# A change to a kernel

A Trainium2 kernel in Tile. Each change is traced through the code before it is run; then its result is given, and at the end why.

## The inputs

From the reference program:

~~~python
kernel_name = 'mk_conv_attn_hybrid_d4_conv_nchw256_a631f3'
~~~

The reference program's inputs, by name, type and shape:

~~~text
x: float32 [2, 256, 32, 32]
L0_conv_Wq: float32 [256, 256]
L0_conv_bq: float32 [256]
L0_conv_Wk: float32 [256, 256]
L0_conv_bk: float32 [256]
L0_conv_Wv: float32 [256, 256]
L0_conv_bv: float32 [256]
L0_conv_Wo: float32 [256, 256]
L0_conv_bo: float32 [256]
L1_conv_gn_w: float32 [256]
L1_conv_gn_b: float32 [256]
L1_conv_w_in: float32 [1536, 256]
L1_conv_w_out: float32 [256, 512]
L1_conv_b_out: float32 [256]
L2_attn_w_qkv: float32 [768, 256]
L2_attn_b_qkv: float32 [768]
L2_attn_rel_pos: float32 [8, 127]
L2_attn_w_out: float32 [256, 256]
L2_attn_b_out: float32 [256]
L2_ffn_Wr: float32 [256, 8]
L2_ffn_br: float32 [8]
L2_ffn_ln_g: float32 [8, 256]
L2_ffn_ln_b: float32 [8, 256]
L2_ffn_W1: float32 [8, 256, 1024]
L2_ffn_b1: float32 [8, 1024]
L2_ffn_W2: float32 [8, 1024, 256]
L2_ffn_b2: float32 [8, 256]
L3_attn_Wt: float32 [256, 32]
L3_attn_Wx: float32 [256, 32]
L3_attn_bh: float32 [32]
L3_attn_Wa: float32 [32, 1]
L3_attn_ba: float32 [1]
L3_ffn_gate_w: float32 [256, 8]
L3_ffn_gate_b: float32 [8]
L3_ffn_W1: float32 [8, 256, 512]
L3_ffn_b1: float32 [8, 512]
L3_ffn_W2: float32 [8, 512, 256]
L3_ffn_b2: float32 [8, 256]
~~~

## The kernel

This version passes the check below. Parts that the changes do not touch are left out, as marked.

~~~python
from contextlib import ExitStack
import numpy as np
import concourse.bacc as bacc
import concourse.bass as bass
import concourse.tile as tile
from concourse import mybir
from concourse._compat import with_exitstack
from concourse.ap import dram_disjoint_views
from concourse.bass_utils import run_bass_kernel_spmd
from concourse.masks import make_identity
F32 = mybir.dt.float32
BF16 = mybir.dt.bfloat16
# ... lines 13 to 17 left out
PSUM = bass.MemoryType.PSUM
P = 128
B, C, N = 2, 256, 1024
T = B * N
NT = T // P
CC = C // P
CH = 512
NCH = T // CH
CHUNKS = NCH * (2 + 4)
WIN = 64
SHIFT = WIN // 2
E = 8
# ... lines 30 to 35 left out
def drain(steps):
    while True:
# ... lines 38 to 41 left out
class Steps:
    def __init__(self, steps):
        self.steps, self.done, self.value = steps, False, None
    def step(self):
        try:
            next(self.steps)
        except StopIteration as end:
            if not self.done:
                self.done, self.value = True, end.value
    def drain(self):
        while not self.done:
# ... lines 53 to 55 left out
class Stack:
    GUARDED = True
    def __init__(self, ctx, tc, ins, out):
        self.tc, self.nc, self.ins, self.out = tc, tc.nc, ins, out
        nc = self.nc
        self.const = ctx.enter_context(tc.tile_pool(name="const", bufs=1))
        self.small = ctx.enter_context(tc.tile_pool(name="small", bufs=4))
        self.ident = self.const.tile([P, P], F32, name="ident")
        make_identity(nc, self.ident)
# ... lines 65 to 82 left out
    def rsqrt(self, var, eps):
        nc = self.nc
        n = var.shape[1]
        every = self.small.tile([P, 4, n], F32, name="rs", tag=f"rs{n}")
# ... lines 87 to 96 left out
    def token_stats(self, mv, src):
        st = self.small.tile([P, 6], F32, name="ln_st")
        self.nc.vector.bn_stats(st, src)
        self.nc.vector.bn_aggr(mv, st)
    def normalise(self, dst, src, mv, eps, scalar=False):
        rs = self.rsqrt(mv[:, :, 1], eps)
        if scalar:
            shift = self.small.tile([P, src.shape[1]], F32, name="nm_shift")
            self.nc.vector.scalar_tensor_tensor(shift, mv[:, :, 0], -1.0, rs, ALU.mult, ALU.mult)
            for i in range(src.shape[1]):
                self.nc.scalar.activation(
                    dst[:, i, :], src[:, i, :], AF.Identity, bias=shift[:, i : i + 1], scale=rs[:, i : i + 1]
                )
            return rs
        for i in range(src.shape[1]):
            self.nc.vector.tensor_scalar(
                dst[:, i, :], src[:, i, :], mv[:, i, 0:1], rs[:, i : i + 1], ALU.subtract, ALU.mult
            )
        return rs
    def norm_again(self, u, var, rs, eps):
# ... lines 117 to 119 left out
        nc.vector.tensor_tensor(again, rs, rs, ALU.mult)
        nc.vector.tensor_tensor(again, again, var, ALU.mult)
        scale = self.rsqrt(again, eps)
        for i in range(n):
            nc.scalar.activation(u[:, i, :], u[:, i, :], AF.Copy, scale=scale[:, i : i + 1])
    def to_channels(self, dst, src, bank):
        nc = self.nc
        for c in range(CC):
            ps = bank(c)
            for k in range(4):
                nc.tensor.transpose(ps[:, k * P : (k + 1) * P], src[:, k, c * P : (c + 1) * P], self.ident)
            if c % 2:
                nc.scalar.copy(dst[:, c, :], ps)
            else:
                nc.vector.tensor_copy(dst[:, c, :], ps)
    def attention(self, chunks, pools):
        nc = self.nc
        p_t, p_o, p_r, sb = pools
        steps = [(c, j) for c in chunks for j in range(c["n"])]
# ... lines 139 to 141 left out
        def score(n):
# ... lines 143 to 145 left out
            for half in range(2):
                part = slice(64 * half, 64 * half + 64)
                nc.tensor.matmul(ps[part, 0, :], lhsT=ka[:, part], rhs=q[0:64, :], start=True, stop=True)
                nc.tensor.matmul(ps[part, 1, :], lhsT=kb[:, part], rhs=q[64:128, :], start=True, stop=True)
# ... lines 150 to 160 left out
        def accumulate(n):
# ... lines 162 to 165 left out
            for r, v in enumerate(c["v"](j)):
                for half in range(2):
                    part = slice(64 * half, 64 * half + 64)
                    nc.tensor.matmul(
                        c["po"][64 * r : 64 * r + 64, half, :], lhsT=v[part, :], rhs=e[part, r, :],
                        start=(j == 0), stop=(j == c["n"] - 1),
                    )
            if j == c["n"] - 1:
                o = sb.tile([P, 2, CH], F32, name="o", bufs=2)
                nc.scalar.copy(o[:, 0, :], c["po"][:, 0, :])
                nc.vector.tensor_copy(o[:, 1, :], c["po"][:, 1, :])
                c["po"] = o
        def divide(c):
# ... lines 179 to 186 left out
            nc.scalar.activation(total, ps, AF.Copy, accum_out=self.added[:, number : number + 1])
# ... lines 188 to 190 left out
            to = c["o"]()
            for half in (slice(0, CH // 2), slice(CH // 2, CH)):
                nc.vector.reciprocal(den[:, half], total[:, half])
                nc.vector.tensor_tensor(to[:, half], o[:, 0, half], den[:, half], ALU.mult)
            nc.gpsimd.tensor_tensor(inverses, inverses, den, ALU.add)
        todo = {}
        later = lambda at, *fs: todo.setdefault(at, []).extend(fs)
        at = 0
        for i, c in enumerate(chunks):
            c["at"] = at
            at += c["n"]
            c["number"] = i
            later(at + 2, lambda c=c: divide(c))
            later(at + c.get("lag", 4), c["finish"])
            for k, extras in c.get("extras", {}).items():
                later(c["at"] + k, *extras)
            if i + 1 < len(chunks):
# ... lines 208 to 214 stand in the diff
                scored += 1
# ... lines 216 to 222 stand in the diff
        sb = ctx.enter_context(self.tc.tile_pool(name="att_sb", bufs=2, side="right"))
        return pool("p_t", 2), pool("p_o", 1), pool("p_r", 2), sb
    def verdict(self):
        nc = self.nc
        tl = lambda name, shape: self.small.tile(shape, F32, name=f"vd_{name}")
        n = self.extremes.shape[1]
        with self.tc.tile_pool(name="vd_ps", bufs=1, space=PSUM) as psum:
            ps = psum.tile([1, n, P], F32, name="ps_vd")
            for r in range(n):
                nc.tensor.transpose(ps[:, r, :], self.extremes[:, r : r + 1], self.ident)
            most = tl("most", [1, n])
            nc.vector.tensor_reduce(most, ps, AX.X, ALU.max)
        ok = tl("ok", [1, n + 1])
        for r, limit in enumerate((2.0**60, 2.0**40, 2.0**40, -(2.0**-60), 20.0)):
# ... lines 237 to 249 left out
    def front(self, xT, weights, tokens, done):
        tc, nc = self.tc, self.nc
        HID = 512
        PAIRS = 4
        with ExitStack() as ctx:
            first = ExitStack()
            pool = lambda on, name, **kw: on.enter_context(tc.tile_pool(name=name, **{"bufs": 1, **kw}))
# ... lines 257 to 260 left out
            w_in, w_out, gn_w, gn_b, b_out = weights()
            wo, bo = self.load(w, "wo", "(c p) o -> p c o", p=P), self.load(w, "bo")
            self.image(xT, 1)
# ... lines 264 to 266 left out
            with ExitStack() as start:
                self.project0(
                    pool(start, "l0_xn"), pool(start, "l0_ps", bufs=4, space=PSUM), xT,
# ... lines 270 to 274 left out
            def output0(t):
                for o in range(CC):
# ... lines 277 to 282 left out
                    x = xT[:, o, t * CH : (t + 1) * CH]
                    nc.vector.scalar_tensor_tensor(x, ps, bo[:, o : o + 1], x, ALU.add, ALU.add)
            def chunk0(t, o):
                def finish():
                    if o == CC - 1:
                        output0(t)
                    if (t, o) == (NCH - 1, CC - 1):
                        first.close()
                        tokens()
                        pools1.append(pool(ctx, "l1_late", side="right"))
                cols = slice(t * CH, (t + 1) * CH)
                return {
                    "prepare": lambda: None,
                    "n": 4 * NT,
                    "q": lambda: q0[:, o, cols],
# ... lines 298 to 301 left out
                    "o": lambda: q0[:, o, cols],
# ... lines 303 to 306 left out
            pools1 = [pool(ctx, "l1_early", side="right")]
            two = pool(ctx, "l1_two", bufs=2, side="right")
            whole = w1.tile([P, P], F32, name="whole")
            nc.gpsimd.memset(whole, 1.0 / C)
            xn, v, oT, q, k = {}, {}, {}, {}, {}
            def norm(b):
                mean, rs = self.group_norm(
                    w1, p_r, xT, b, lambda ps, rows: [
                        nc.tensor.matmul(
                            ps[:, o : o + 1], lhsT=whole, rhs=rows[:, c : c + 1],
                            start=(c == 0), stop=(c == CC - 1),
                        )
                        for o in range(CC) for c in range(CC)
                    ]
                )
                xn[b] = pools1[0].tile([P, CC, N], F32, name="xn")
                for c in range(CC):
                    nc.vector.tensor_scalar(
                        xn[b][:, c, :], xT[:, c, b * N : (b + 1) * N],
                        mean[:, c : c + 1], rs[:, c : c + 1], ALU.subtract, ALU.mult,
                    )
                    nc.vector.tensor_scalar(
                        xn[b][:, c, :], xn[b][:, c, :], gn_w[:, c : c + 1], gn_b[:, c : c + 1],
                        ALU.mult, ALU.add,
                    )
                v[b] = pools1[b].tile([P, N // P, HID], F32, name="v")
            def values(b, i):
                ps = bank()
                for c in range(CC):
                    nc.tensor.matmul(
                        ps, lhsT=xn[b][:, c, i * P : (i + 1) * P], rhs=w_in[:, c, 2 * HID :],
# ... lines 338 to 375 stand in the diff
                    return oT[b][:, pair, cols]
                cols = slice(t * CH, (t + 1) * CH)
# ... lines 378 to 384 stand in the diff
                    "v": lambda j: [v[b][:, j, (2 * pair + r) * 64 : (2 * pair + r + 1) * 64] for r in range(2)],
                    "o": goes_to,
# ... lines 387 to 396 stand in the diff
                        if step < c["n"]:
                            c.setdefault("extras", {}).setdefault(step, []).append(f)
                            break
                        step -= c["n"]
            self.attention(chunks, pools)
    def project0(self, pool, psum, xT, weights, to):
        nc = self.nc
        wq, wk, wv, bq, bk, bv = weights
        q, k, v = to
        group = pool.tile([P, P // 8, 8], F32, name="group")
        nc.gpsimd.memset(group, 1.0 / 8.0)
# ... lines 408 to 413 left out
            fill=0.0, base=7, channel_multiplier=-1,
        )
        group = group.rearrange("p a b -> p (a b)")
        xn = pool.tile([P, CC, T], F32, name="xn")
        def project(weight, o, t):
            ps = psum.tile([P, CH], F32, name="ps_qk", tag="ps_row")
            for c in range(CC):
                nc.tensor.matmul(
                    ps, lhsT=weight[:, c, o * P : (o + 1) * P], rhs=xn[:, c, t * CH : (t + 1) * CH],
                    start=(c == 0), stop=(c == CC - 1),
                )
# ... lines 425 to 432 stand in the diff
                )
                for at in range(b * N, (b + 1) * N, CH):
                    for c in range(CC):
                        nc.vector.tensor_scalar(
                            xn[:, c, at : at + CH], xT[:, c, at : at + CH],
                            mean[:, c : c + 1], rs[:, c : c + 1], ALU.subtract, ALU.mult,
                        )
            for o in range(CC):
                ps = project(wk, o, t)
                for r in range(2):
                    mine, other = (slice(64 * a, 64 * a + 64) for a in (r, 1 - r))
                    to = k[mine, 2 * o + r, cols]
                    if r:
                        nc.scalar.activation(to, ps[mine], AF.Identity, bias=bk[mine, o : o + 1])
                    else:
                        nc.vector.tensor_scalar(to, ps[mine], bk[mine, o : o + 1], None, ALU.add)
                    nc.sync.dma_start(out=k[other, 2 * o + r, cols], in_=to)
            for o in range(CC):
                nc.vector.tensor_scalar(q[:, o, cols], project(wq, o, t), bq[:, o : o + 1], 0.125, ALU.add, ALU.mult)
            for i in range(t * CH // P, (t + 1) * CH // P):
                ps = psum.tile([P, C], F32, name="ps_v", tag="ps_row")
                for c in range(CC):
                    nc.tensor.matmul(
                        ps, lhsT=xn[:, c, i * P : (i + 1) * P], rhs=wv[:, c, :],
# ... lines 457 to 462 left out
    def group_norm(self, pool, psum, xT, b, average):
        nc = self.nc
        st = pool.tile([P, CC, 2, 6], F32, name="gn_st")
        mv = pool.tile([P, CC, 2], F32, name="gn_mv")
        for c in range(CC):
            for k in range(2):
                at = b * N + k * CH
                nc.vector.bn_stats(st[:, c, k, :], xT[:, c, at : at + CH])
            nc.vector.bn_aggr(mv[:, c, :], st[:, c])
        mean, var = self.pool_stats(pool, psum, mv, average)
        return mean, self.rsqrt(var, 1e-5)
    def pool_stats(self, pool, psum, mv, average):
        nc = self.nc
        n = mv.shape[1]
        out = []
        d = pool.tile([P, n], F32, name="gs_d")
        for step in range(2):
            ps = psum.tile([P, n], F32, name="ps_gs", tag="ps_row")
            average(ps, mv[:, :, 0] if step == 0 else d)
            got = pool.tile([P, n], F32, name=f"gs_{step}")
            nc.vector.tensor_copy(got, ps)
            out.append(got)
            if step == 0:
                nc.vector.tensor_tensor(d, mv[:, :, 0], got, ALU.subtract)
                nc.vector.tensor_tensor(d, d, d, ALU.mult)
                nc.vector.tensor_tensor(d, d, mv[:, :, 1], ALU.add)
# ... lines 489 to 495 left out
    def window_attention(self, t, u, uT, weights, amid):
# ... lines 497 to 499 left out
        with ExitStack() as ctx:
            w = ctx.enter_context(tc.tile_pool(name="wa_w", bufs=1))
            sb = ctx.enter_context(tc.tile_pool(name="wa_sb", bufs=2))
            psum = lambda name, bufs: ctx.enter_context(tc.tile_pool(name=name, bufs=bufs, space=PSUM))
            p_mm, p_s, p_av = psum("wa_mm", 2), psum("wa_s", 1), psum("wa_av", 1)
            w_qkv, w_out, b_qk, b_v, b_out = weights
            ps = p_mm.tile([P, C], F32, name="ps_mm")
            for c in range(CC):
                nc.tensor.matmul(
                    ps, lhsT=b_v[:, c : c + 1].to_broadcast([P, P]), rhs=w_out[:, c, :],
                    start=(c == 0), stop=(c == CC - 1),
                )
            nc.vector.tensor_tensor(b_out, b_out, ps, ALU.add)
            for i in range(NT):
                nc.gpsimd.tensor_tensor(t[:, i, :], t[:, i, :], b_out, ALU.add)
# ... lines 515 to 533 left out
            def project(g, part):
                to, first, name = ((q, 0, "qh"), (k, CC, "kh"))[part]
                to[g] = sb.tile([P, CC, CH], F32, name=name)
                for o in range(CC):
                    ps = p_mm.tile([P, CH], F32, name="ps_mm")
                    at = (first + o) * P
                    for c in range(CC):
                        nc.tensor.matmul(
                            ps, lhsT=w_qkv[:, c, at : at + P], rhs=uT[:, c, g * CH : (g + 1) * CH],
                            start=(c == 0), stop=(c == CC - 1),
                        )
                    bias_of = b_qk[:, first + o : first + o + 1]
                    nc.scalar.activation(to[g][:, o, :], ps, AF.Identity, bias=bias_of)
            def value(g):
                for i in range(4 * g, 4 * g + 4):
                    v[i] = sb.tile([P, C], F32, name="va", bufs=9)
                    ps = p_mm.tile([P, C], F32, name="ps_mm")
                    for c in range(CC):
                        nc.tensor.matmul(
                            ps, lhsT=uT[:, c, i * P : (i + 1) * P], rhs=w_qkv[:, c, 2 * C :],
                            start=(c == 0), stop=(c == CC - 1),
                        )
                    nc.scalar.copy(v[i], ps)
            def scores(g):
                s = p_s.tile([P, Q, 4, CC, WIN], F32, name="ps_s")
                for n in range(4):
                    for o in range(CC):
                        for r in range(2):
                            cols = slice(n * P + WIN * r, n * P + WIN * (r + 1))
                            for a in range(Q):
                                rows = slice(D * a, D * (a + 1))
                                nc.tensor.matmul(
                                    s[WIN * r : WIN * (r + 1), a, n, o, :], lhsT=k[g][rows, o, cols],
                                    rhs=q[g][rows, o, cols], start=True, stop=True,
                                )
                for n in range(4):
# ... lines 570 to 572 left out
                    nc.scalar.activation(e[i], s[:, :, n], AF.Exp, scale=float(D) ** -0.5)
                    nc.gpsimd.tensor_tensor(e[i], e[i], of, ALU.mult)
            spare = []
            def free(k=0):
                if not spare:
                    s = p_s.tile([P, Q, 4, CC, WIN], F32, name="ps_s")
                    spare.extend(s[:, a].rearrange("p n o q -> p (n o q)") for a in range(Q))
                spare.append(spare.pop(0))
                return spare[-1]
            outs = {}
            def values(i):
                to = av[:, :, i % 2]
                l, va = e.pop(i), v.pop(i)
                for a in range(Q):
                    for r in range(2):
                        rows = slice(WIN * r, WIN * (r + 1))
                        nc.tensor.matmul(
                            to[D * a : D * (a + 1), r, 1, :], lhsT=self.ones[rows, 0:D],
                            rhs=l[rows, a], start=True, stop=True,
                        )
                for o in range(CC):
                    for a in range(Q):
                        h = o * Q + a
                        for r in range(2):
                            rows = slice(WIN * r, WIN * (r + 1))
                            nc.tensor.matmul(
                                to[D * a : D * (a + 1), r, 0, WIN * o : WIN * (o + 1)],
# ... lines 600 to 603 left out
                nc.vector.reciprocal(rec, turn(to[:, :, 1, :]))
                outs[i] = sb.tile([P, CC, 2, WIN], F32, name="oT")
                nc.vector.tensor_tensor(outs[i], turn(to[:, :, 0, :]), rec, ALU.mult)
            def output(i):
                oT = outs.pop(i)
                ps = p_mm.tile([P, C], F32, name="ps_mm")
                for c in range(CC):
                    nc.tensor.matmul(
                        ps, lhsT=oT[:, c].rearrange("p r q -> p (r q)"), rhs=w_out[:, c, :],
# ... lines 613 to 615 left out
            stages = (lambda g: project(g, 0), lambda g: project(g, 1), scores, value)
            for stage in stages:
                stage(0)
            for i in range(NT):
                values(i)
                if i // 4 + 1 < NCH:
# ... lines 622 to 641 left out
    def tables(self):
# ... lines 643 to 645 left out
        tmp = ctx.enter_context(self.tc.tile_pool(name="dp_tmp", bufs=1))
# ... lines 647 to 657 left out
        self.spare = tl("spare", [P, BOTH])
# ... lines 659 to 661 left out
        before = tmp.tile([P, P], F32, name="dp_before")
# ... lines 663 to 666 left out
        self.before = tl("before_bf", [P, P], BF16)
        nc.vector.tensor_copy(self.before, before)
        W = N // P * E
# ... lines 670 to 673 left out
        same = tmp.tile([W, W + E], F32, name="dp_same")
        nc.vector.tensor_scalar(same, low, 0.0, None, ALU.is_equal)
        later = tmp.tile([W, W + E], F32, name="dp_later")
# ... lines 677 to 702 left out
        ps = bank(1)[:, 0 : 4 * 32 * J].rearrange("p (k j) -> p k j", k=4)
# ... lines 704 to 741 left out
    def dispatch(self, pool, keep, bank, hots, before=None):
# ... lines 743 to 745 left out
        W = NT * E
# ... lines 747 to 749 left out
        ps = bank(0)[0:W, 0:1]
        nc.tensor.matmul(ps, lhsT=chosen, rhs=self.ones_bf[:, 0:1], start=True, stop=True)
        count = tl("count", [W, P], BF16)
        nc.vector.tensor_scalar(count, self.ones_bf[0:W, :], ps, None, ALU.mult)
        ps = bank(1)[:, 0 : W + E]
# ... lines 755 to 761 left out
        n, some, limit, low_at, high_at = (one(x) for x in ("n", "some", "limit", "low_at", "high_at"))
# ... lines 763 to 821 left out
        slot = tl("slot", [P, 2, NT])
# ... lines 823 to 858 left out
        spare, row = tl("spare", [P, all_blocks]), tl("row", [P, all_blocks])
# ... lines 860 to 871 left out
    def experts(self, pools, banks, rows, given, slots, w1, w2, hid, scaled):
# ... lines 873 to 897 left out
        def turn(b):
# ... lines 899 to 902 left out
            xT = sb.tile([P, CC, P], F32, name="xgT")
# ... lines 904 to 923 left out
        def middle(b, n):
# ... lines 925 to 929 left out
            for j in range(CH // P):
                at = CC * hid + n * (CH // P) + j
                cols = slice(j * P, (j + 1) * P)
# ... lines 933 to 1033 left out
    def additive_attention(self, ctx, aa, t, u, light, done):
        tc, nc = self.tc, self.nc
        U, R, J, M = self.UNITS, self.ROWS, self.GROUPS, self.FOURS
        sb = ctx.enter_context(tc.tile_pool(name="aa_sb", bufs=1))
# ... lines 1038 to 1069 left out
        def turn(i, p, a):
# ... lines 1071 to 1073 left out
            for j in range(4):
                nc.tensor.transpose(pt[:, j, :], p[:, (4 * a + j) * P : (4 * a + j + 1) * P], self.ident)
            nc.vector.tensor_copy(turned[i][:, 4 * a : 4 * a + 4, :], pt)
        def values(i, rec):
            b = i // (N // P)
            ptT = turned.pop(i)
            av = p_t.tile([P, 4, P], F32, name="ps_pt").rearrange("p k q -> p (k q)")[:, 0:C]
# ... lines 1081 to 1089 left out
        for n in range(len(groups) + 5):
# ... lines 1091 to 1101 left out
            if i >= 0 and m == 4:
                values(i, soft.pop(i)[1])
                done(i)
# ... lines 1105 to 1121 left out
    def image(self, xT, b):
        nc = self.nc
        for c in range(CC):
            src = self.ins["x"][b, c * P : (c + 1) * P, :]
            nc.sync.dma_start(out=xT[:, c, b * N : (b + 1) * N - SHIFT], in_=src[:, SHIFT:])
            nc.scalar.dma_start(out=xT[:, c, (b + 1) * N - SHIFT : (b + 1) * N], in_=src[:, :SHIFT])
    def run(self):
        tc, nc, ins = self.tc, self.nc, self.ins
        PER = N // P
        with ExitStack() as ctx:
            window = ExitStack()
            xw = window.enter_context(tc.tile_pool(name="wa_in", bufs=1, side="right"))
            with tc.tile_pool(name="xT", bufs=1, side="right") as xp:
                xT = xp.tile([P, CC, T], F32, name="xT")
                self.image(xT, 0)
                have, windows = {}, []
                def weights():
                    windows.extend(self.window_weights(xw))
                    return self.layer1_weights(xp)
                def tokens():
                    tok = ctx.enter_context(tc.tile_pool(name="tok", bufs=1))
                    for name, shape in (
                        ("t", [P, NT, C]), ("u", [P, NT, C]), ("uT", [P, CC, T]), ("mv", [P, 4, NT, 2])
                    ):
                        have[name] = tok.tile(shape, F32, name=name)
                def stats(which, i):
                    self.token_stats(have["mv"][:, which, i], have["t"][:, i])
# ... lines 1149 to 1157 stand in the diff
                    for i in range(tiles.start, tiles.stop):
                        stats(which, i)
                    rs = self.normalise(u[:, tiles], t[:, tiles], mv[:, which, tiles], 1e-5, scalar=True)
# ... lines 1161 to 1177 stand in the diff
            aa = self.additive_weights(ctx.enter_context(tc.tile_pool(name="aa_w", bufs=1)))
            enter = lambda on, name, **kw: on.enter_context(tc.tile_pool(name=name, **{"bufs": 1, **kw}))
            def in_turn(pool, tag, n):
                return lambda k=0: pool.tile([P, CH], F32, name=f"bk_{tag}", tag=tag, bufs=n)
            keep = [[enter(ctx, f"keep{layer}{b}") for b in range(B)] for layer in range(2)]
            lists = enter(ctx, "lists")
            routers = []
            for weight, bias in (("wr", "br"), ("gate_w", "gate_b")):
                pool = enter(ctx, f"w_{weight}")
                routers.append((self.router(pool, weight), self.load_row(pool, bias)))
            shape = [2 * T + BOTH * P, C]
            rows = [[tc.dram_tile([N, C], F32, name=f"rows{b}") for b in range(B)]]
            given = [[tc.dram_tile(shape, F32, name=f"given{b}") for b in range(B)]]
            all_rows, all_given = tc.dram_tile([T, C], F32, name="rows"), tc.dram_tile(shape, F32, name="given")
            rows.insert(0, [all_rows[b * N : (b + 1) * N] for b in range(B)])
            top = [[keep[layer][b].tile([P, 2, PER], F32, name="top") for b in range(B)] for layer in range(2)]
            def ready(layer, b, bank, before=None):
                mine = slice(b * PER, (b + 1) * PER)
                wr, br = routers[layer]
                if layer == 0:
                    found = norms(1, b, bank)
                    yield
                    self.norm_again(u[:, mine], *found, 1e-5)
                for g in range(2 * b, 2 * b + 2):
                    if layer == 1:
                        norm(3, g, bank)
# ... lines 1204 to 1219 left out
            ahead = Steps(ready(0, 0, bank))
            def amid(i, of, free):
                if i < NT - 5:
                    now["bank"] = of
                    if i >= PER:
# ... lines 1225 to 1243 left out
            def prepare(b, bank, of, bufs, *queues):
                for i in range(b * PER, (b + 1) * PER):
                    self.combine(of.tile([P, 2, C], F32, name="yt", bufs=bufs), t[:, i], all_given[b * 2 * N : (b + 1) * 2 * N], top[0][b], i - b * PER, queues)
                    stats(2, i)
                    yield
                for g in range(2 * b, 2 * b + 2):
                    norm(2, g, bank)
# ... lines 1251 to 1253 left out
            def end(b, bank, of):
                for i in range(PER):
                    y = uT.rearrange("p c (a d) -> p (c a) d", d=CH)[:, i].rearrange("p (k c) -> p k c", k=2)
                    self.combine(y, t[:, b * PER + i], given[0][b], top[1][b], i, (nc.sync, nc.scalar))
# ... lines 1258 to 1261 left out
                    for c in range(CC):
                        ps = bank()
                        for k in range(4):
                            nc.tensor.transpose(
                                ps[:, k * P : (k + 1) * P], t[:, b * PER + i - 3 + k, c * P : (c + 1) * P],
                                self.ident,
                            )
                        y = of.tile([P, CH], F32, name="y_f", bufs=4)
                        nc.scalar.copy(y, ps)
                        to = self.out[b, c * P : (c + 1) * P, :]
                        n = min(CH, N - SHIFT - at)
                        nc.sync.dma_start(out=to[:, at + SHIFT : at + SHIFT + n], in_=y[:, :n])
                        if n < CH:
                            nc.scalar.dma_start(out=to[:, : CH - n], in_=y[:, n:])
            with ExitStack() as side:
# ... lines 1277 to 1281 left out
                wp = enter(weights, "ex_w2", bufs=2, side="right")
                other = Steps(ready(0, 1, bank, ahead))
                second = Steps(mixture(
                    0, wp, lambda b: rows[0][0] if b < SURE else all_rows, all_given, BOTH, lambda b: (ahead if b < SURE else other).value
                ))
                for k in range(2 * BLOCKS + 3):
                    if k > 1:
                        other.step()
                    if k == 2 * SURE - 5:
                        other.drain()
                        self.extreme(other.value[4][:, 0, 0:1])
# ... lines 1293 to 1299 stand in the diff
                bank = banks["h"]
                then = Steps(prepare(1, bank, sb, 3, nc.sync, nc.sync))
                routed = Steps(ready(1, 0, bank))
                first = None
                for n in self.additive_attention(
                    ad, aa, t, u, lambda n: half - 14 <= n < half + 20, lambda i: stats(3, i)
                ):
                    if n < half - 2:
                        if n % 2 == 0:
                            second.step()
                        if n > half - 15:
# ... lines 1311 to 1316 left out
                    elif n > half + 4 and not routed.done:
                        routed.step()
                    elif routed.done:
# ... lines 1320 to 1323 left out
            with ExitStack() as side:
                bank = in_turn(enter(side, "side_ps2", space=PSUM), "m", 3)
                other = Steps(ready(1, 1, bank))
                while not other.done:
# ... lines 1328 to 1331 left out
                ending = Steps(end(0, bank, of))
                for _ in third(1, other.value, enter(side, "ex_w4", bufs=5)):
                    ending.step()
                ending.drain()
                drain(end(1, bank, of))
            weights.close()
class General(Stack):
    GUARDED = False
    def front(self, xT, weights, tokens, done):
        self.image(xT, 1)
        self.layer0(xT)
# ... lines 1343 to 1350 stand in the diff
        def scan(chunk):
            q, k = chunk["q"](), chunk["k"]()
            nk = k.shape[1]
            nm = self.small.tile([P, 4], F32, name="nm")
            for s in range(4):
                m = self.small.tile([P, nk // CH], F32, name="m", tag=f"m{nk}")
                for j in range(nk // CH):
                    ps = p_s.tile([P, CH], F32, name="ps_scan")
                    nc.tensor.matmul(
                        ps, lhsT=q[0:64, s * P : (s + 1) * P], rhs=k[0:64, j * CH : (j + 1) * CH],
                        start=True, stop=True,
# ... lines 1362 to 1365 left out
        def row(chunk, nm):
            q = chunk["q"]()
            ps = p_r.tile([P, CH], F32, name="ps_row")
            for s in range(4):
                nc.tensor.transpose(ps[0:1, s * P : (s + 1) * P], nm[:, s : s + 1], self.ident)
            nc.vector.tensor_copy(q[64:65, :], ps[0:1, :])
        def weigh(chunk, after):
# ... lines 1373 to 1375 left out
            ready = []
            def accumulate():
                i, e = ready.pop(0)
                nc.tensor.matmul(po, lhsT=v(i), rhs=e, start=(i == 0), stop=(i == n - 1))
            for i in range(n):
# ... lines 1381 to 1384 left out
                ready.append((i, e))
# ... lines 1386 to 1389 left out
            while ready:
# ... lines 1391 to 1395 left out
        chunks[0]["prepare"]()
        nm = scan(chunks[0])
        row(chunks[0], nm)
        for i, chunk in enumerate(chunks):
            after = lambda: None
            if i + 1 < len(chunks):
                new = chunks[i + 1]
# ... lines 1403 to 1406 left out
    def attention_pools(self, ctx):
        pool = lambda name, bufs: ctx.enter_context(self.tc.tile_pool(name=name, bufs=bufs, space=PSUM))
        sb = ctx.enter_context(self.tc.tile_pool(name="att_sb", bufs=2))
        return pool("p_s", 3), pool("p_t", 2), pool("p_o", 2), pool("p_r", 1), sb
    def layer0(self, xT):
        tc, nc = self.tc, self.nc
        with ExitStack() as ctx:
            w = ctx.enter_context(tc.tile_pool(name="l0_w", bufs=1))
            big = ctx.enter_context(tc.tile_pool(name="l0_big", bufs=1))
# ... lines 1416 to 1424 left out
            with tc.tile_pool(name="l0_xn", bufs=1) as xp, tc.tile_pool(
                name="l0_ps", bufs=4, space=PSUM
            ) as psum:
# ... lines 1428 to 1438 left out
                st = xp.tile([P, CC * B, 2, 6], F32, name="gn_st")
                mv = xp.tile([P, CC * B, 2], F32, name="gn_mv")
                for c in range(CC):
                    for b in range(B):
                        for k in range(2):
                            at = b * N + k * CH
                            nc.vector.bn_stats(st[:, c * B + b, k, :], xT[:, c, at : at + CH])
                        nc.vector.bn_aggr(mv[:, c * B + b, :], st[:, c * B + b])
                mean, var = self.pool_stats(xp, psum, mv, lambda ps, r: nc.tensor.matmul(
                    ps, lhsT=group, rhs=r, start=True, stop=True))
                rs = self.rsqrt(var, 1e-5)
                xn = xp.tile([P, CC, T], F32, name="xn")
                for c in range(CC):
                    for b in range(B):
                        j = c * B + b
                        nc.vector.tensor_scalar(
                            xn[:, c, b * N : (b + 1) * N], xT[:, c, b * N : (b + 1) * N],
                            mean[:, j : j + 1], rs[:, j : j + 1], ALU.subtract, ALU.mult,
                        )
                for weight, bias, to, scale in ((wk, bk, kT, 1.0), (wq, bq, qT, 0.125)):
                    for o in range(CC):
                        for t in range(NCH):
                            ps = psum.tile([P, CH], F32, name="ps_qk", tag="ps_row")
                            for c in range(CC):
                                nc.tensor.matmul(
                                    ps, lhsT=weight[:, c, o * P : (o + 1) * P],
                                    rhs=xn[:, c, t * CH : (t + 1) * CH],
                                    start=(c == 0), stop=(c == CC - 1),
                                )
                            for r in range(2):
                                at = (2 * o + r) * T + t * CH
                                half = slice(64 * r, 64 * r + 64)
                                nc.vector.tensor_scalar(
                                    to[0:64, at : at + CH], ps[half, :], bias[half, o : o + 1],
                                    scale, ALU.add, ALU.mult,
                                )
                for i in range(NT):
                    ps = psum.tile([P, C], F32, name="ps_v", tag="ps_row")
                    for c in range(CC):
                        nc.tensor.matmul(
                            ps, lhsT=xn[:, c, i * P : (i + 1) * P], rhs=wv[:, c, :],
# ... lines 1480 to 1488 left out
            def output(t):
                for o in range(CC):
# ... lines 1491 to 1496 left out
                    x = xT[:, o, t * CH : (t + 1) * CH]
                    nc.vector.scalar_tensor_tensor(x, ps, bo[:, o : o + 1], x, ALU.add, ALU.add)
            def chunk(t, h):
                def prepare():
                    if h == 0:
                        outs[t] = sb.tile([P, CC, CH], F32, name="oT")
# ... lines 1503 to 1511 left out
            self.attention([chunk(t, h) for t in range(NCH) for h in range(4)], pools)
    def layer1(self, xT, w_in, w_out, gn_w, gn_b, b_out):
        tc, nc = self.tc, self.nc
        HEADS, HID = 8, 512
        with ExitStack() as ctx:
            w = ctx.enter_context(tc.tile_pool(name="l1_w", bufs=1))
            big = ctx.enter_context(tc.tile_pool(name="l1_big", bufs=1))
            qk = ctx.enter_context(tc.tile_pool(name="l1_qk", bufs=3))
            whole = w.tile([P, P], F32, name="whole")
            nc.gpsimd.memset(whole, 1.0 / C)
            pools = self.attention_pools(ctx)
            p_r = pools[3]
            st = w.tile([P, CC * B, 2, 6], F32, name="gn_st")
            mv = w.tile([P, CC * B, 2], F32, name="gn_mv")
            for c in range(CC):
                for b in range(B):
                    for k in range(2):
                        at = b * N + k * CH
                        nc.vector.bn_stats(st[:, c * B + b, k, :], xT[:, c, at : at + CH])
                    nc.vector.bn_aggr(mv[:, c * B + b, :], st[:, c * B + b])
            def average(ps, rows):
                for o in range(CC):
                    for c in range(CC):
                        nc.tensor.matmul(
                            ps[:, o * B : (o + 1) * B], lhsT=whole, rhs=rows[:, c * B : (c + 1) * B],
                            start=(c == 0), stop=(c == CC - 1),
                        )
            mean, var = self.pool_stats(w, p_r, mv, average)
            rs = self.rsqrt(var, 1e-5)
            xn, v, oT, q, k = {}, {}, {}, {}, {}
            def image(b):
                xn[b] = big.tile([P, CC, N], F32, name="xn", bufs=2)
                for c in range(CC):
                    j = c * B + b
                    nc.vector.tensor_scalar(
                        xn[b][:, c, :], xT[:, c, b * N : (b + 1) * N],
                        mean[:, j : j + 1], rs[:, j : j + 1], ALU.subtract, ALU.mult,
# ... lines 1549 to 1554 left out
                oT[b] = big.tile([P, HID // P, N], F32, name="oT")
# ... lines 1556 to 1564 left out
            def heads(b, pair):
                for part, to, scale in ((0, q, 0.125), (1, k, 1.0)):
                    for r in range(2):
                        to[b, 2 * pair + r] = qk.tile([65, N], F32, name="qh" if part == 0 else "kh")
                    for t in range(N // CH):
                        ps = p_r.tile([P, CH], F32, name="ps_row")
                        for c in range(CC):
                            at = part * HID + pair * P
                            nc.tensor.matmul(
                                ps, lhsT=w_in[:, c, at : at + P], rhs=xn[b][:, c, t * CH : (t + 1) * CH],
                                start=(c == 0), stop=(c == CC - 1),
                            )
                        for r in range(2):
                            nc.scalar.activation(
                                to[b, 2 * pair + r][0:64, t * CH : (t + 1) * CH],
                                ps[64 * r : 64 * r + 64, :], AF.Copy, scale=scale,
                            )
                for r in range(2):
                    nc.gpsimd.memset(k[b, 2 * pair + r][64:65, :], 1.0)
# ... lines 1584 to 1595 left out
            def chunk(b, h, t):
# ... lines 1597 to 1601 left out
                cols = slice(t * CH, (t + 1) * CH)
# ... lines 1603 to 1615 left out
    def window_attention(self, t, u, uT, weights, amid):
        tc, nc = self.tc, self.nc
        H, D = 8, 32
        with ExitStack() as ctx:
            w = ctx.enter_context(tc.tile_pool(name="wa_w", bufs=1))
            sb = ctx.enter_context(tc.tile_pool(name="wa_sb", bufs=2))
            psum = lambda name, bufs: ctx.enter_context(tc.tile_pool(name=name, bufs=bufs, space=PSUM))
            p_mm, p_s, p_pt, p_av = psum("wa_mm", 2), psum("wa_s", 2), psum("wa_pt", 1), psum("wa_av", 2)
            w_qkv = self.load(w, "w_qkv", "(c p) o -> p c o", p=P)
            w_out = self.load(w, "wa_w_out", "(c p) o -> p c o", p=P)
            b_qk = self.load(w, "b_qk")
            b_v, b_out = self.load_row(w, "b_v"), self.load_row(w, "wa_b_out")
# ... lines 1628 to 1644 left out
            def project(g):
                q[g] = sb.tile([D, H, CH], F32, name="qh")
                k[g] = sb.tile([D, H, CH], F32, name="kh")
                for o in range(2 * CC):
                    ps = p_mm.tile([P, CH], F32, name="ps_mm")
                    for c in range(CC):
                        nc.tensor.matmul(
                            ps, lhsT=w_qkv[:, c, o * P : (o + 1) * P], rhs=uT[:, c, g * CH : (g + 1) * CH],
                            start=(c == 0), stop=(c == CC - 1),
                        )
                    for r in range(4):
                        to = (q if o < CC else k)[g][:, (o % CC) * 4 + r, :]
                        rows = slice(D * r, D * (r + 1))
                        if r % 2:
                            nc.scalar.activation(to, ps[rows, :], AF.Identity, bias=b_qk[rows, o : o + 1])
                        else:
                            nc.vector.tensor_scalar(to, ps[rows, :], b_qk[rows, o : o + 1], None, ALU.add)
            def scores(i):
# ... lines 1663 to 1678 left out
                for h in range(H):
                    for r in range(2):
                        cols = slice(at + WIN * r, at + WIN * (r + 1))
# ... lines 1682 to 1695 left out
            def values(i):
# ... lines 1697 to 1710 left out
                tr = p_mm.tile([P, CC, P], F32, name="ps_mm")
                for c in range(CC):
                    nc.tensor.transpose(tr[:, c, :], o[:, c * P : (c + 1) * P], self.ident)
                oT = sb.tile([P, CC, P], F32, name="oT")
# ... lines 1715 to 1812 left out
~~~

## The check

Each version is built for the chip and then run in the instruction-level simulator with its race detector on. The run must end, and the outputs must be finite and agree with the reference within bounds. A version can fail by a data race, a semaphore race, a deadlock, NaN or inf, wrong values, a read of memory that it has not written, or a refusal by the build. The simulator fills memory that was never written with NaN and refuses most reads of bytes that still belong to an earlier tile. Tile gives a tile its slot at its first write; tiles of one tag take their slots in the order in which the code first writes them, while other ready work may be reordered; a deadlock over slots is found when the kernel is built.

## Change 1, to the kernel above

~~~diff
--- before.py
+++ after.py
@@ -208,7 +208,8 @@
                 later(at - 4, chunks[i + 1]["prepare"])
         chunks[0]["prepare"]()
         scored = 0
-        for n in range(at + 5):
+        n = 0
+        while n < at or todo:
             ahead = 2 if 0 < n < at and steps[n][1] == 0 else 1
             while scored < min(n + ahead + 1, at):
                 score(scored)
@@ -216,7 +217,9 @@
             if n < at:
                 accumulate(n)
             for f in todo.pop(n, []):
-                f()
+                for i, g in enumerate(f() or []):
+                    later(n + 1 + i, g)
+            n += 1
         nc.vector.tensor_reduce(self.extremes[:, 1:2], inverses, AX.X, ALU.max)
     def attention_pools(self, ctx):
         pool = lambda name, bufs: ctx.enter_context(self.tc.tile_pool(name=name, bufs=bufs, space=PSUM))
@@ -338,38 +341,50 @@
                         start=(c == 0), stop=(c == CC - 1),
                     )
                 nc.scalar.copy(v[b][:, i, :], ps)
-            def heads(b, pair):
-                for part, to, scale in ((0, q, 0.125), (1, k, 1.0)):
-                    to[b, pair] = two.tile([P, N], F32, name="qh" if part == 0 else "kh")
-                    for t in range(N // CH):
-                        ps = bank()
-                        for c in range(CC):
-                            at = part * HID + pair * P
-                            nc.tensor.matmul(
-                                ps, lhsT=w_in[:, c, at : at + P], rhs=xn[b][:, c, t * CH : (t + 1) * CH],
-                                start=(c == 0), stop=(c == CC - 1),
-                            )
-                        nc.scalar.activation(to[b, pair][:, t * CH : (t + 1) * CH], ps, AF.Copy, scale=scale)
-            def output1(b):
-                for t in range(N // CH):
-                    for o in range(CC):
-                        ps = bank()
-                        for c in range(PAIRS):
-                            nc.tensor.matmul(
-                                ps, lhsT=w_out[:, c, o * P : (o + 1) * P],
-                                rhs=oT[b][:, c, t * CH : (t + 1) * CH],
-                                start=(c == 0), stop=(c == PAIRS - 1),
-                            )
-                        x = xT[:, o, b * N + t * CH : b * N + (t + 1) * CH]
-                        nc.vector.scalar_tensor_tensor(x, ps, b_out[:, o : o + 1], x, ALU.add, ALU.add)
+            def project(b, pair, part, t, to):
+                ps = bank()
+                for c in range(CC):
+                    at = part * HID + pair * P
+                    nc.tensor.matmul(
+                        ps, lhsT=w_in[:, c, at : at + P], rhs=xn[b][:, c, t * CH : (t + 1) * CH],
+                        start=(c == 0), stop=(c == CC - 1),
+                    )
+                nc.scalar.activation(to, ps, AF.Copy, scale=1.0 if part else 0.125)
+            spare = []
+            def heads(b, pair, t):
+                q[b, pair, t] = two.tile([P, CH], F32, name="qh")
+                project(b, pair, 0, t, q[b, pair, t])
+                if t:
+                    return
+                if b and pair >= 2:
+                    if not spare:
+                        spare.append(pools1[0].tile([P, N // P, HID], F32, name="v"))
+                    at = (pair - 2) * (N // CH)
+                    k[b, pair] = spare[0][:, at : at + N // CH, :].rearrange("p a d -> p (a d)")
+                else:
+                    k[b, pair] = two.tile([P, N], F32, name="kh")
+                for i in range(N // CH):
+                    project(b, pair, 1, i, k[b, pair][:, i * CH : (i + 1) * CH])
+            def output1(b, t, o):
+                ps = bank()
+                for c in range(PAIRS):
+                    nc.tensor.matmul(
+                        ps, lhsT=w_out[:, c, o * P : (o + 1) * P], rhs=oT[b][:, c, t * CH : (t + 1) * CH],
+                        start=(c == 0), stop=(c == PAIRS - 1),
+                    )
+                x = xT[:, o, b * N + t * CH : b * N + (t + 1) * CH]
+                nc.vector.scalar_tensor_tensor(x, ps, b_out[:, o : o + 1], x, ALU.add, ALU.add)
             def chunk1(b, pair, t):
                 def prepare():
-                    if t == 0 and pair:
-                        heads(b, pair)
+                    if pair or t:
+                        heads(b, pair, t)
                 def finish():
-                    if pair == PAIRS - 1 and t == N // CH - 1:
-                        output1(b)
-                        done(b, bank)
+                    if pair == PAIRS - 1 and (b or t):
+                        follow = []
+                        for i in (t,) if b else (0, 1):
+                            follow += [lambda i=i, o=o: output1(b, i, o) for o in range(CC)]
+                            follow += done(b * (N // CH) + i, bank)
+                        return follow
                 def goes_to():
                     if b not in oT:
                         oT[b] = pools1[1].tile([P, PAIRS, N], F32, name="oT")
@@ -378,7 +393,7 @@
                 return {
                     "prepare": prepare,
                     "n": N // P,
-                    "q": lambda: q[b, pair][:, cols],
+                    "q": lambda: q[b, pair, t],
                     "k": lambda j: [
                         k[b, pair][64 * r : 64 * r + 64, j * P : (j + 1) * P] for r in range(2)
                     ],
@@ -387,10 +402,11 @@
                     "finish": finish,
                 }
             chunks = [chunk0(t, o) for t in range(NCH) for o in range(CC)]
-            chunks += [chunk1(b, p, t) for b in range(B) for p in range(PAIRS) for t in range(N // CH)]
+            chunks += [chunk1(0, p, t) for p in range(PAIRS) for t in range(N // CH)]
+            chunks += [chunk1(1, p, t) for t in range(N // CH) for p in range(PAIRS)]
             for b, at, first_step, apart in ((0, NCH, 8, 4), (1, NCH * CC + 5, N // P - 2, 1)):
                 ready = [lambda b=b: norm(b), *(lambda b=b, i=i: values(b, i) for i in range(N // P))]
-                ready += [lambda: None, lambda b=b: heads(b, 0)]
+                ready += [lambda: None, lambda b=b: heads(b, 0, 0)]
                 for i, f in enumerate(ready):
                     step = first_step + apart * i
                     for c in chunks[at:]:
@@ -425,8 +441,8 @@
             return ps
         for t in range(NCH):
             cols = slice(t * CH, (t + 1) * CH)
-            if t % 2 == 0:
-                b = t * CH // N
+            if t < B:
+                b = t
                 mean, rs = self.group_norm(
                     pool, psum, xT, b,
                     lambda ps, rows: nc.tensor.matmul(ps, lhsT=group, rhs=rows, start=True, stop=True),
@@ -1149,9 +1165,8 @@
                 def norm(which, g, bank):
                     tiles = slice(4 * g, 4 * g + 4)
                     t, u, uT, mv = (have[n] for n in ("t", "u", "uT", "mv"))
-                    rs = self.normalise(u[:, tiles], t[:, tiles], mv[:, which, tiles], 1e-5)
+                    self.normalise(u[:, tiles], t[:, tiles], mv[:, which, tiles], 1e-5, scalar=which == 0)
                     self.to_channels(uT[:, :, g * CH : (g + 1) * CH], u[:, tiles], bank)
-                    return mv[:, which, tiles, 1], rs
                 def norms(which, b, bank):
                     tiles = slice(b * PER, (b + 1) * PER)
                     t, u, uT, mv = (have[n] for n in ("t", "u", "uT", "mv"))
@@ -1161,17 +1176,18 @@
                     for g in range(tiles.start // 4, tiles.stop // 4):
                         self.to_channels(uT[:, :, g * CH : (g + 1) * CH], u[:, 4 * g : 4 * g + 4], bank)
                     return mv[:, which, tiles, 1], rs
-                def done(b, bank):
-                    for i in range(b * PER, (b + 1) * PER):
-                        ps = bank(0)[:, 0:C].rearrange("p (c d) -> p c d", c=CC)
-                        for c in range(CC):
-                            nc.tensor.transpose(ps[:, c, :], xT[:, c, i * P : (i + 1) * P], self.ident)
-                        to = have["t"][:, i, :].rearrange("p (c d) -> p c d", c=CC)
-                        if i % 2:
-                            nc.scalar.copy(to, ps)
-                        else:
-                            nc.vector.tensor_copy(to, ps)
-                    norms(0, b, bank)
+                def token(i, bank):
+                    ps = bank(0)[:, 0:C].rearrange("p (c d) -> p c d", c=CC)
+                    for c in range(CC):
+                        nc.tensor.transpose(ps[:, c, :], xT[:, c, i * P : (i + 1) * P], self.ident)
+                    to = have["t"][:, i, :].rearrange("p (c d) -> p c d", c=CC)
+                    if i % 2:
+                        nc.scalar.copy(to, ps)
+                    else:
+                        nc.vector.tensor_copy(to, ps)
+                    stats(0, i)
+                def done(g, bank):
+                    return [*(lambda i=i: token(i, bank) for i in range(4 * g, 4 * g + 4)), lambda: norm(0, g, bank)]
                 self.front(xT, weights, tokens, done)
                 t, u, uT = (have[n] for n in ("t", "u", "uT"))
                 self.tables()
@@ -1293,7 +1309,7 @@
                         inv.close()
                     second.step()
                 for k, _ in enumerate(prepare(0, bank, enter(side, "outputs2"), PER, nc.sync, nc.scalar)):
-                    if k >= PER:
+                    if k == 2 or k >= PER:
                         second.step()
             with ExitStack() as ad:
                 half = PER * self.FOURS
@@ -1343,8 +1359,9 @@
         self.layer1(xT, *weights())
         tokens()
         with self.tc.tile_pool(name="tok_ps", bufs=4, space=PSUM) as psum:
-            for b in range(B):
-                done(b, lambda k: psum.tile([P, CH], F32, name="tr"))
+            for g in range(NCH):
+                for f in done(g, lambda k: psum.tile([P, CH], F32, name="tr")):
+                    f()
     def attention(self, chunks, pools):
         nc = self.nc
         p_s, p_t, p_o, p_r, sb = pools
~~~

### Trace

1. The diff, hunk by hunk.
 - `attention` loop: `for n in range(at + 5)` becomes `while n < at or todo`. A callback may now return a list, which is queued at steps n+1, n+2 and so on.
 - Layer 1 of `front`: `heads(b, pair)` becomes `heads(b, pair, t)`. Tag `qh` in pool `l1_two` shrinks to `[P, CH]`, one tile per (b, pair, t). `kh` stays `[P, N]`, but for b=1 and pair 2 or 3 k lives in a second `v` tile of `l1_early`. `output1` is split by (t, o), and `finish` returns a list.
 - Chunk dict: `"q"` returns the whole small tile.
 - Chunk order: b=0 keeps pair outer and t inner; b=1 gets t outer and pair inner. The extras call `heads(b, 0, 0)`.
 - `project0`: the group norm of image b runs at t = b (0 and 1) instead of t = 0 and 2.
 - `norm`/`done`/`token`: statistics, transposes and normalisation of tokens now go by groups of 4 tiles; `norm` no longer returns anything.
 - `prepare(0, ...)` loop: one extra `second.step()` at k == 2.
 - `General.front`: loops over g in range(NCH) and runs each returned function.

2. Loop numbers. Layer 0 has NCH·CC = 8 chunks of `4 * NT` = 64 steps. Layer 1 has 16 chunks of 8 steps. `at` ends at 512 + 128 = 640. Let s(i) be the first step of chunk i: s(8)=512, s(13)=552, s(14)=560, s(15)=568, s(16)=576, s(24)=640. Can `while n < at or todo` run for ever? A key below n would do it. Returned functions get keys n+1+i, prepares get s(i+1)-4, divides get +2, finishes get +4 by default. All keys lie ahead of n, and the printed `norm`, `token`, `output1` and `heads` return None. With the default lag the last finish is at 644 with 2 + 5 = 7 followers, so the loop stops after 651. For n ≥ at, `0 < n < at and steps[n][1] == 0` short-circuits. This closes.

3. Slots of `qh`, 2 buffers. Order of first writes: (0,0,0) in chunk 4 by the extras, then one per chunk at s(i)-4, with (1,0,0) at chunk 15. At that step all scores of chunk 14 have been issued, because `scored` runs ahead of n, so its slot is the one reused. (1,1,0) at s(17)-4 reuses chunk 15's slot, whose scores are already issued. This closes.

4. Slots of `kh`, 2 buffers, sequence (0,0),(0,1),(0,2),(0,3),(1,0),(1,1). (1,0) takes the slot of (0,2), last read in chunk 13, and is written at s(15). (1,1) takes that of (0,3), last read in chunk 15, and is written at s(17)-4 = 580. For b=1 both stay live through chunks 20 and 21, and no later `kh` is written. (1,2) and (1,3) use `spare[0][:, at : at + N // CH, :]`, that is rows 0:2 and 2:4 of [P, 8, 512], each 2·512 = 1024 = N columns. That tile takes the slot of `v[0]`, whose last accumulate is in chunk 15; the first write is at s(18)-4 = 588. This closes.

5. `oT`, one buffer in `pools1[1]`. `oT[0]` is read by the split `output1(0, ...)`, queued from the finish at s(16)+4 = 580 onto steps 581 to 584 with the default lag. `oT[1]` is first written by the divide of chunk 16 at s(17)+2 = 586. The readers come first in code, so this closes.

6. `xn`, one buffer. `xn[b] = pools1[0].tile([P, CC, N], F32, name="xn")` is the same call for both images, and `pools1 = [pool(ctx, "l1_early", side="right")]` uses the default `"bufs": 1`. So `xn[1]` needs the slot of `xn[0]`. When is `xn[1]` first written? The extras tuple `(1, NCH * CC + 5, N // P - 2, 1)` starts at chunk 13, step 6: n = 552 + 6 = 558, `norm(1)`. Next, `values(1, 0)` is at 559 and `values(1, 1..7)` at 560 to 566.

7. When is `xn[0]` last read? In the old code the last reader was `heads(0, 3)`, called by the prepare of chunk 14 at s(14)-4 = 556, two steps before `norm(1)`. Chunk 15 had t = 1 and prepared nothing. In the new code `if pair or t: heads(b, pair, t)` also calls `heads(0, 3, 1)` at s(15)-4 = 564. It runs `project(0, 3, 0, 1, ...)`, whose matmuls take `rhs=xn[b][:, c, t * CH : (t + 1) * CH]` with b = 0, columns 512:1024. That read of `xn[0]` is coded six steps after the first write of `xn[1]`.

8. Could the scheduler rescue this by moving the late projection ahead of `norm(1)`? Other ready work may be reordered, so the route must be checked. The projection writes `ps = bank()`. `values(1, 0)` at 559 also writes `ps = bank()`, from `lhsT=xn[b][:, c, ...]` with b = 1, and five more `values(1, i)` are coded by 564. The body of `bank` is in left-out lines, but both closures call the same `bank()` with no argument, so their PSUM tiles share a tag. Tiles of one tag are first written in code order, so the projection's PSUM tile cannot be written before that of `values(1, 0)`.

9. The cycle follows. `values(1, 0)` needs `xn[1]`. `xn[1]` needs the slot of `xn[0]` released. The release waits for all accessors of `xn[0]`, including `project(0, 3, 0, 1)`. That projection needs its `bank()` tile, which must follow the one of `values(1, 0)`. No engine timing breaks this. The slot is not handed over while a reader is pending, so it appears as a stalled allocation and not as a stale read.

10. Does image 0 have the same fault at its start? `norm(0)` is at chunk 4 step 8 and `heads(0, 0, 0)` at step 48, with no earlier `xn` in the pool. No. Image 1's later heads, up to (1,3,1) in chunk 23, read `xn[1]` with no successor. These are clear.

11. `project0`: at t = 0 columns 0:1024 of `xn` are written and at t = 1 columns 1024:2048. The projections at t = 0, 1 need the first half, those at t = 2, 3 the second. `self.image(xT, 1)` is issued before. Closed.

12. `done`: `token` writes `have["t"]` and its statistics before `norm(0, g)` reads them, and `output1` for those columns precedes both. In b = 0 the list has 4 + 10 = 14 entries. `norm` without a return value is called as a bare statement in the printed `ready` and `prepare`; in `done` it is the body of a lambda, whose None the loop's `f() or []` takes as an empty list. For `General`, `done(g, ...)` runs all functions, with g from 0 to 3 covering all 16 tiles. Closed.

13. The extra `second.step()` at k == 2 advances a generator whose body is left out; nothing printed decides it. An exhausted `Steps` is harmless by the `except StopIteration` branch.

14. Weighing: the arithmetic of the new q, k and output pieces holds. The one fault is the added `heads(0, 3, 1)`, which reads single-buffered `xn[0]` after `xn[1]` has claimed the slot, with `bank()` order closing the circle. It holds on every schedule and arises at slot assignment, before any simulation. The forecast is a deadlock found by the build.

Verdict before the run: it deadlocks (chance of passing: 5 in 100).

### Result

The version deadlocked.

~~~text
DeadlockException: Deadlock detected!
Tile xn_7557 (needed by I-7558, InstTensorScalarPtr from kernel.py::327) is waiting for a slot of tag 'xn' (without tag= or offset=, a tile's tag is its name) of pool 'l1_early' (bufs=1); all of that tag's slots are held by xn_3707.
If the tiles on a line above must be live at the same time, raise bufs= for their tag or give some of them another tag.
  line 1826, in kernel: with tile.TileContext(nc) as tc:
~~~

## Trying a fix

Steps 7 to 9 found this fault: `xn_7557`, waiting in `l1_early`, is `xn[1]`, and `xn_3707` is `xn[0]`. A repair must code `norm(1)` after step 564 and `heads(1, 0, 0)` before the score at 575; shifting the extras needs no more space.

~~~diff
--- before.py
+++ after.py
@@ -405,7 +405,7 @@
             chunks += [chunk1(0, p, t) for p in range(PAIRS) for t in range(N // CH)]
             chunks += [chunk1(1, p, t) for t in range(N // CH) for p in range(PAIRS)]
-            for b, at, first_step, apart in ((0, NCH, 8, 4), (1, NCH * CC + 5, N // P - 2, 1)):
+            for b, at, first_step, apart in ((0, NCH, 8, 4), (1, NCH * CC + 6, 5, 1)):
                 ready = [lambda b=b: norm(b), *(lambda b=b, i=i: values(b, i) for i in range(N // P))]
-                ready += [lambda: None, lambda b=b: heads(b, 0, 0)]
+                ready += [lambda b=b: heads(b, 0, 0)]
                 for i, f in enumerate(ready):
                     step = first_step + apart * i
~~~

`norm(1)` moves to 565, the values to 566 through 573 and `heads(1, 0, 0)` to 574, one step before its first score. The last reader of `xn[0]` at 564 now precedes the new tile. Image 0's heads move from step 48 to 44 of chunk 4, with free slots. Space is unchanged. The remaining risk is a second fault hidden behind the first, such as the extra `second.step()`, whose generator is left out. Chance of passing: 80 in 100.

The patched version passed the check.

The run confirms that coding `norm(1)` at 565 cures the deadlock; the patched version was not run on a chip. "A repair must code `norm(1)` after step 564" is too strong: projecting `q[0, 3, 1]` at 556 would also remove the late reader, though `qh` would likely need more buffers. Given up: `norm(1)` and the values of image 1 are coded seven steps later, `heads(1, 0, 0)` six, and the empty spacer step of both images is gone. Neither edit was tested alone.

## Why change 1 failed

The rule is Tile's: a slot passes to the next tile of its tag only when the users of the old tile are done, and tiles of one tag are first written in code order. The projection's place behind `values(1, 0)` is likely, since the body of `bank` is left out. Before the change chunk 15 prepared nothing, and the last reader, `heads(0, 3)`, was coded two steps ahead of `norm(1)`.

On a chip. The build stops while the instructions are being ordered, so no program exists and nothing reaches a chip.

The trace in hindsight. Step 5 is false in its numbers and its reason. The loop in `finish` adds two `output1` calls and then the five entries of `done` for each i, so the calls `output1(0, 0, o)` fall on 581 and 582 and the calls `output1(0, 1, o)` on 588 and 589, not all on 581 to 584. The last two read `oT[0]` after the first write of `oT[1]` is coded at 586, so the readers do not all come first in code. The patched version keeps this order and passed, so it is not a deadlock there; likely those reads can be moved ahead, since no printed line ties them to `oT[1]`.

Steps 6 and 7 decided the result. The message does not print the PSUM link of step 8, which rested on the left-out body of `bank`; that link, which the cycle of step 9 also uses, stays likely. Step 13 rested on a left-out generator body; the patched version passed with the extra `second.step()` in it. The slot arguments of steps 3 and 4 also met no objection in that run, in which `heads(1, 0, 0)` is coded at 574 instead of 568.

To carry over. When a change splits a producer into later calls, recompute the step of the last read of every tile whose slot is used again, and compare it with the step at which the tile that takes that slot is first written. A read coded after that write deadlocks only where something also keeps the scheduler from moving the read ahead of it; the late reads of `oT[0]` passed.
